# A change to a kernel

A Trainium2 kernel in raw Bass. Each change is traced through the code before it is run; then its result is given, and at the end why.

## The inputs

The reference program's inputs, by name, type and shape:

~~~text
L0_attn_x: float32 [8, 512, 128]
L0_attn_ln1_g: float32 [128]
L0_attn_ln1_b: float32 [128]
L0_attn_Wq: float32 [128, 1024]
L0_attn_Wk: float32 [128, 1024]
L0_attn_Wv: float32 [128, 1024]
L0_attn_Wo: float32 [1024, 128]
L0_attn_ln2_g: float32 [128]
L0_attn_ln2_b: float32 [128]
L0_attn_Wf1: float32 [128, 512]
L0_attn_Wf2: float32 [512, 128]
L0_ffn_gate_w: float32 [128, 8]
L0_ffn_gate_b: float32 [8]
L0_ffn_w1: float32 [8, 128, 512]
L0_ffn_b1: float32 [8, 512]
L0_ffn_w2: float32 [8, 512, 128]
L0_ffn_b2: float32 [8, 128]
~~~

## The kernel

This version passes the check below. Parts that the changes do not touch are left out, as marked.

~~~python
from contextlib import ExitStack
import concourse.bass as bass
from concourse import mybir
F32 = mybir.dt.float32
F32R = mybir.dt.float32r
BF16 = mybir.dt.bfloat16
U32 = mybir.dt.uint32
I32 = mybir.dt.int32
ALU = mybir.AluOpType
ACT = mybir.ActivationFunctionType
AX = mybir.AxisListType
# ... lines 12 to 17 stand in the diff
NF = 4
F = NF * P
E = 8
TOKENS = B * T
EPS_LN = 1e-5
EPS_DEN = 1e-6
WIDE = 2 * P
# ... lines 25 to 29 left out
YRING = 6
# ... lines 31 to 38 left out
UNITS = [(b, 0, CH) for b in range(B - 2)] + [(b, c, CH // 2) for b in (B - 2, B - 1) for c in (0, CH // 2)]
TURN = list(range(10))
BY_PE = list(range(2, 10))
READ = 8
def build(nc, x_d, ln1_g, ln1_b, wq_d, wk_d, wv_d, wo_d, ln2_g, ln2_b, wf1_d, wf2_d,
# ... lines 44 to 47 left out
    with ExitStack() as ctx:
        def sb(name, shape, dt=F32):
            return ctx.enter_context(nc.sbuf_tensor(name, shape, dt))
        def sem(name):
            return ctx.enter_context(nc.semaphore(name))
# ... lines 53 to 57 left out
        wf2 = [sb(f"wf2_{k}", [P, F], F32R) for k in ("hi", "lo")]
        w1 = [sb(f"w1_{k}", [P, E * F], F32R) for k in ("hi", "lo")]
        w2 = sb("w2", [P, E * F])
        b1_cols = sb("b1_cols", [P, E * NF])
        w1_now = [[sb(f"w1_now{n}_{k}", [P, F], F32R) for k in ("hi", "lo")] for n in range(2)]
        stage = sb("stage", [P, 2, F])
# ... lines 64 to 69 stand in the diff
        neg_half = sb("neg_half", [P, CH])
        iota_e = sb("iota_e", [P, E])
        gw = sb("gw", [P, E])
        gb = sb("gb", [P, E])
        v_aug = sb("v_aug", [P, CH * H * DV1])
        va = v_aug[:, :].rearrange("p (c h j) -> p c h j", c=CH, h=H)
        w_in = [w2[:, n * 1024:(n + 1) * 1024] for n in range(4)]
        PARTS = [(0, 0, P), (1, 0, P), (2, 0, 512), (0, P, 1024), (1, P, 1024), (2, 512, 1024)]
        hT = [[sb(f"hT{n}_{k}", [P, T], F32R) for k in ("hi", "lo")] for n in range(2)]
# ... lines 79 to 85 stand in the diff
        def take(n, back=None):
            if back is not None:
# ... lines 88 to 91 left out
        def chunks(ap):
            return ap.rearrange("p (c d) -> p c d", c=CH)
# ... lines 94 to 101 stand in the diff
        xres = chunks(take(T))
        h32 = take(T)
        g32 = [take(T)]
        behind = spot[0]
        g32 = g32 + [take(T)]
        x1_flat = take(T)
        x1 = chunks(x1_flat)
        xx1 = chunks(take(T))
# ... lines 110 to 138 left out
        mv = [sb(f"mv{n}", [P, CH, 2]) for n in range(3)]
        ve = [sb(f"ve{n}", [P, CH]) for n in range(3)]
        rstd = [sb(f"rstd{n}", [P, CH]) for n in range(3)]
# ... lines 142 to 174 left out
        tile_e = sb("tile_e", [P, TILES], I32)
        tile_r = sb("tile_r", [P, TILES], I32)
# ... lines 177 to 194 stand in the diff
        ld_wq, ld_wk, ld_wv, ld_wo, ld_cols, ld_gate, ld_w2_b1, ld_b2 = (
            sem(n) for n in ("ld_wq", "ld_wk", "ld_wv", "ld_wo", "ld_cols", "ld_gate", "ld_w2_b1", "ld_b2"))
        wof_hi, wof_lo = sem("wof_hi"), sem("wof_lo")
        ld_xln, ld_xres = sem("ld_xln"), sem("ld_xres")
        cst, cst_dve, whi, wlo, w1hi, w1lo = (sem(n) for n in ("cst", "cst_dve", "whi", "wlo", "w1hi", "w1lo"))
        q_mm, k_mm, v_mm, sc_mm, kt_mm, u_mm, o_mm, ot_mm, wo_mm = (
# ... lines 201 to 208 stand in the diff
            sem(n) for n in ("f1_mm", "yt_mm", "h2_mm", "ff1_mm", "ff2_mm", "y2_mm", "x3_mm", "gate_mm", "rank_mm"))
        h32_sb, h_hi, h_lo, x1_sb, xx_sb, h232_sb, h2_hi, h2_lo, gelu_sb, g_hi, g_lo = (
            sem(n) for n in ("h32_sb", "h_hi", "h_lo", "x1_sb", "xx_sb", "h232_sb", "h2_hi", "h2_lo", "gelu_sb",
                             "g_hi", "g_lo"))
        y2_sb, s3_sb, x3T_sb, lg_sb, lg_st, ex_sb, tp, rk, cnt_sb, rt_sb, dup_sb, x3_st, sct = (
            sem(n) for n in ("y2_sb", "s3_sb", "x3T_sb", "lg_sb", "lg_st", "ex_sb", "tp", "rk", "cnt_sb", "rt_sb", "dup_sb",
                             "x3_st", "sct"))
# ... lines 216 to 218 left out
        xt_mm, l1_mm, l2_mm, xt_hi, xt_lo, w1_now_hi, w1_now_lo, ht_a, ht_v, yb_sb, yw_sb = (
            sem(n) for n in ("xt_mm", "l1_mm", "l2_mm", "xt_hi", "xt_lo", "w1_now_hi", "w1_now_lo", "ht_a", "ht_v", "yb_sb", "yw_sb"))
        ld_x3 = sem("ld_x3")
        ld_z = [sem(f"ld_z{u}") for u in range(len(UNITS))]
        z_sum, c_sb, c_mm, c_st, c_mv, c_ve, c_r, c_nm, c_out = (
            sem(n) for n in ("z_sum", "c_sb", "c_mm", "c_st", "c_mv", "c_ve", "c_r", "c_nm", "c_out"))
# ... lines 225 to 231 stand in the diff
        PLAN_PADS = PLAN_CLASSES + 2
        PLAN_DONE = PLAN_PADS + 16
        HALF = NF // 2
# ... lines 235 to 252 left out
        def _(sp):
# ... lines 254 to 337 left out
        def _(pe):
# ... lines 339 to 342 left out
            def blk(c, n=P):
                return slice(c * n, (c + 1) * n)
            ALLT = slice(0, T)
            def turn(out, src):
                for c in range(CH):
                    mm = pe.transpose(out[:, blk(c)], src(c), ident[:, :])
                return mm
            def q_proj(par, p):
                split3(bkA[:, :], wq, blk(p), hT[par], ALLT).then_inc(q_mm, 1)
            def k_proj(par, p):
                split3(bkB[:, :], wk, blk(p), hT[par], ALLT).then_inc(k_mm, 1)
            def v_proj(par, half, c, bk=bkE):
                h, out = hT[par], bk[:, :]
                pe.matmul(out, h[0][:, blk(c)], wv[0][:, blk(half, 512)], start=True, stop=False)
                pe.matmul(out, h[1][:, blk(c)], wv[0][:, blk(half, 512)], start=False, stop=False)
                pe.matmul(out, h[0][:, blk(c)], wv[1][:, blk(half, 512)], start=False, stop=True).then_inc(v_mm, 1)
            def front_t(b):
                pe.wait_ge(ln_x[0], b + 1)
# ... lines 361 to 367 stand in the diff
                if p == 0 and g > 0:
                    pe.wait_ge(yT_sb, g // PAIRS)
                split3(bkY[:, :], wo, blk(p), oT, ALLT, first=(p == 0), last=(p == PAIRS - 1)).then_inc(wo_mm, 1)
            def y_t(b, out):
                pe.wait_ge(yT_sb, b + 1)
                turn(out, lambda c: colT[:, blk(c)]).then_inc(yt_mm, 1)
            def h2_t(b, out):
                pe.wait_ge(ln_x[1], b + 1)
                turn(out, lambda c: x1[:, c, :]).then_inc(h2_mm, 1)
            def ffn1(b, f, out):
# ... lines 378 to 389 stand in the diff
            def x3_t(b, out):
                pe.wait_ge(ln_x[2], b + 1)
                turn(out, lambda c: routed[:, c, 0, 0:D]).then_inc(x3_mm, 1)
            def gate(b, out):
                pe.wait_ge(x3T_sb, b + 1)
                for c in range(CH):
                    mm = pe.matmul(out[:, blk(c, E)], colT[:, blk(c)], gw[:, :], start=True, stop=True)
                mm.then_inc(gate_mm, 1)
            def ranks(b, out):
# ... lines 399 to 404 left out
                for c in range(CH):
                    mm = pe.matmul(out[:, CH * E:(CH + 1) * E], ones_b[:, :], chosen[:, c, :], start=(c == 0),
# ... lines 407 to 443 stand in the diff
            def a_free(g):
                pe.wait_ge(q_phi, min(g + 2, B * PAIRS))
            def b_free(g):
                pe.wait_ge(k_phi, min(g + 2, B * PAIRS))
            def step(b, p):
                g = b * PAIRS + p
# ... lines 450 to 540 stand in the diff
            pe.wait_ge(h_lo, 1)
            pe.wait_ge(wlo, 1)
            q_proj(0, 0)
            pe.wait_ge(wlo, 2)
            k_proj(0, 0)
# ... lines 546 to 552 left out
            X, L, Y, R, S = bank[0], bank[2:4], bank[5:7], bank[1], bank[7]
            def expert(t):
                return pe.value_load(tile_e[0:1, t:t + 1], min_val=0, max_val=E - 1)
            def rows_t(t):
# ... lines 557 to 560 left out
                for k in range(2):
                    mm = pe.transpose(X[:, blk(k)], xg[n][:, k, 0:D], ident[:, :])
# ... lines 563 to 573 left out
            def layer2(t):
# ... lines 575 to 578 left out
                for k in range(2):
                    for f in range(NF):
                        mm = pe.matmul(Y[t % 2][:, blk(k)], hTe[t % 2][:, f, blk(k)],
# ... lines 582 to 600 left out
            def x3_tail():
                pe.wait_ge(y2_sb, B)
                x3_t(b, R)
            def gate_tail():
                pe.wait_ge(s3_sb, B)
                gate(b, S)
# ... lines 607 to 617 stand in the diff
            pe.wait_ge(w1lo, E)
            layer1(0)
# ... lines 620 to 625 stand in the diff
            layer1(2)
            layer2(1)
            h2_t(b, S)
            rows_t(4)
# ... lines 630 to 632 left out
            rows_t(5)
            layer1(4)
# ... lines 635 to 641 stand in the diff
            y2_t(b, S)
            rows_t(7)
# ... lines 644 to 670 left out
        def _(act):
# ... lines 672 to 681 left out
            def front_high(b, par):
                act.wait_ge(h32_sb, b + 1)
                copy(hT[par][0][:, :], h32).then_inc(h_hi, 1)
# ... lines 685 to 699 left out
            def x3_copy(b, src):
                act.wait_ge(x3_mm, b + 1)
                copy(colT, src[:, :]).then_inc(x3T_sb, 1)
# ... lines 703 to 708 left out
            def ktok_copy(g):
                act.wait_ge(kt_mm, g + 1)
                copy(ktok, bkC[:, :].rearrange("p (c d) -> p c d", c=CH)).then_inc(kt_sb, 1)
            def w1_high(e):
                act.wait_ge(ld_stage[e % 2], 16 * (e // 2 + 2))
                copy(w1[0][:, e * F:(e + 1) * F], stage[:, e % 2, :]).then_inc(w1hi, 1)
            def q_exps(g):
# ... lines 716 to 719 left out
            def k_exps(g):
# ... lines 721 to 724 left out
            def v_copy(n, half, c, bk=bkE):
                act.wait_ge(v_mm, n)
                copy(va[:, c, half * 8:(half + 1) * 8, 0:DH],
                     bk[:, :].rearrange("p (h j) -> p h j", h=8)).then_inc(v_sb, 1)
            def step(b, p):
# ... lines 730 to 770 stand in the diff
                        e[t] = expert(t)
# ... lines 772 to 807 left out
            X, L, R, S = bank[0], bank[2:4], bank[1], bank[7]
# ... lines 809 to 919 left out
        def _(dve):
# ... lines 921 to 925 left out
            def low(out, whole, high):
                return dve.tensor_tensor(out, whole, f32(high), ALU.subtract)
# ... lines 928 to 944 left out
            def front_stats(b):
                dve.wait_ge(ld_xln, 16 * (b + 1))
                ln_stats(0, xln, b)
            def front_apply(b):
                ln_apply(0, lambda c: xln[:, c, :], xln, b)
            def front_low(b, par):
                dve.wait_ge(h_hi, b + 1)
                dve.wait_ge(h32_sb, b + 1)
                low(hT[par][1][:, :], h32, hT[par][0][:, :]).then_inc(h_lo, 1)
            def residual1(b, src):
                dve.wait_ge(yt_mm, b + 1)
                dve.wait_ge(ld_xres, 16 * (b + 1))
                dve.tensor_tensor(x1, bank_chunks(src), xres, ALU.add).then_inc(x1_sb, 1)
            def stats1(b):
                dve.wait_ge(x1_sb, b + 1)
                ln_stats(1, x1, b)
            def norm2(b):
                dve.wait_ge(xx_sb, b + 1)
                ln_apply(1, lambda c: x1[:, c, :], x1, b)
            def low2(b):
                dve.wait_ge(h2_hi, b + 1)
                dve.wait_ge(h232_sb, b + 1)
                low(h2T[1][:, :], h232, h2T[0][:, :]).then_inc(h2_lo, 1)
            def g_high(b, fs):
                for f in fs:
                    dve.wait_ge(gelu_sb, b * NF + f + 1)
                    dve.tensor_copy(gT[0][:, f, :], g32[f]).then_inc(g_hi, 1)
            def residual2(b, src):
                dve.wait_ge(y2_mm, b + 1)
                dve.tensor_tensor(xx1, bank_chunks(src), xx1, ALU.add).then_inc(s3_sb, 1)
# ... lines 975 to 977 left out
            def norm3(b):
                ln_apply(2, lambda c: routed[:, c, 0, 0:D], xx1, b)
# ... lines 980 to 1011 left out
            def place(b, src):
# ... lines 1013 to 1028 left out
            def q_phis(g, gp):
                dve.wait_ge(q_exp, g + 1)
                phi(qT[gp], bkA, e_q).then_inc(q_phi, 1)
            def k_phis(g, gp):
                dve.wait_ge(k_exp, g + 1)
                phi(kT[gp], bkB, e_k).then_inc(k_phi, 1)
            def ot_low(g):
                dve.wait_ge(ot_hi, g + 1)
# ... lines 1037 to 1044 stand in the diff
                    "p h (c j) -> p h c j", c=CH)
                den4 = den[:, :].rearrange("p (h c) -> p h c", h=2)
                dve.tensor_scalar(den4, o4[:, :, :, DH], EPS_DEN, None, ALU.max).then_inc(o_den, 1)
                dve.wait_ge(o_den, 2 * g + 1)
                dve.reciprocal(rden[:, :], den[:, :]).then_inc(o_den, 1)
                dve.wait_ge(o_den, 2 * g + 2)
                dve.tensor_tensor(on.rearrange("p c (h j) -> p h c j", h=2), o4[:, :, :, 0:DH],
                                  rden[:, :].rearrange("p (h c) -> p h c", h=2).unsqueeze(3).broadcast_to(
# ... lines 1053 to 1139 stand in the diff
                ins.then_inc(plan, 1)
                dve.wait_ge(plan, planned[0])
            def tiles_by_expert(rows, out):
                then(dve.tensor_tensor(gt32[:, :, :], rows[:, :].unsqueeze(2).broadcast_to([P, E, MS]),
# ... lines 1144 to 1163 left out
            def plan_full_tiles():
# ... lines 1165 to 1169 left out
            def plan_experts():
                experts_of(le, EARLY, ntc[:, :], nt[:, :])
            def plan_rows():
                rows_of(le, 0, EARLY)
                assert planned[0] == PLAN_ROWS
# ... lines 1175 to 1193 left out
            def fill_padding():
                then(dve.tensor_copy(pads[:, :, :, D].bitcast(U32), padf[:, 0:E, :]))
            def plan_padding():
                then(dve.tensor_scalar(padi[:, :], base[:, :], pcol[:, 0:1], None, ALU.add))
# ... lines 1198 to 1203 stand in the diff
            def part_low(n):
# ... lines 1205 to 1229 left out
            X, L, Y, R, S = bank[0], bank[2:4], bank[5:7], bank[1], bank[7]
# ... lines 1231 to 1271 left out
            def unit_stats(u):
                n, nth = UNITS[u][2], TURN.index(u) + 1
                rows = unit_rows(u)
                if u in BY_PE:
                    rows = unit_bank(u)
                    dve.wait_ge(c_mm, BY_PE.index(u) + 1)
                for c in range(n):
                    ins = dve.bn_stats(u_stats[:, u, c, :], rows[:, c, :])
# ... lines 1280 to 1282 left out
                for c in range(n):
                    ins = dve.bn_aggr(u_mv[:, u, c, :], u_stats[:, u, c, :])
# ... lines 1285 to 1287 left out
            def unit_shift(u):
                n = UNITS[u][2]
                dve.wait_ge(c_r, TURN.index(u) + 1)
                dve.scalar_tensor_tensor(out=u_nmr[:, u, 0:n], in0=u_mv[:, u, 0:n, 0], scalar=-1.0, in1=u_rs[:, u, 0:n],
                                         op0=ALU.mult, op1=ALU.mult).then_inc(c_nm, 1)
# ... lines 1293 to 1299 stand in the diff
            rows_lo(0)
            ot_low(g_last)
# ... lines 1302 to 1392 left out
        def _(pool):
            def count(v):
                return v if isinstance(v, int) else pool.snap(pool.to_reg(v))
            def rstds(k, i):
# ... lines 1397 to 1402 left out
                pool.tensor_tensor(rstd[k][:, :], ve[k][:, :], neg_half[:, :], ALU.pow).then_inc(ln_r[k], 1)
            def twice(b):
                nth = count(b + 1)
# ... lines 1406 to 1411 stand in the diff
                pool.wait_ge(ln_x[2], nth)
                pool.tensor_copy(routed[:, :, 1, 0:D], routed[:, :, 0, 0:D]).then_inc(dup_sb, 1)
            def g_low(b, fs):
                for f in fs:
# ... lines 1416 to 1436 left out
            then(pool.memset(ident[:, :], 0.0))
            then(pool.affine_select(out=ident[:, :], in_=ident[:, :], compare_op=ALU.not_equal, fill=1.0, base=0,
                                    pattern=[[-1, P]], channel_multiplier=1), False)
            rstds(0, 0)
# ... lines 1441 to 1446 stand in the diff
            fl = dict(allow_small_or_imprecise_dtypes=True)
# ... lines 1448 to 1463 left out
            def split_rest(n, w, src):
                pool.tensor_copy(w[0][:, :], src).then_inc(wof_hi, 1)
                pool.wait_ge(wof_hi, n + 1)
                pool.tensor_tensor(w[1][:, :], src, w[0][:, :].bitcast(F32), ALU.subtract).then_inc(wof_lo, 1)
# ... lines 1468 to 1471 left out
            def sequence(b):
                def paced(c):
                    if b > 1:
                        pool.wait_ge(sc_mm, b * PAIRS + c + 1)
# ... lines 1476 to 1497 stand in the diff
            def store(t):
                n = t % RING
# ... lines 1500 to 1552 left out
~~~

## The check

Each version is built for the chip and then run in the instruction-level simulator with its race detector on. The run must end, and the outputs must be finite and agree with the reference within bounds. A version can fail by a data race, a semaphore race, a deadlock, NaN or inf, wrong values, a read of memory that it has not written, or a refusal by the build. The simulator fills memory that was never written with NaN and refuses most reads of bytes that still belong to an earlier tile.

## Change 1, to the kernel above

~~~diff
--- before.py
+++ after.py
@@ -12,6 +12,8 @@
 P = 128
 B, T, D = 8, 512, 128
 CH = T // P
+SUB = 64
+NS = T // SUB
 H, DH = 16, 64
 PAIRS = H // 2
 DV1 = DH + 1
@@ -64,6 +66,8 @@
         b2_rows = stage[:, :, :].rearrange("p a f -> p (a f)")
         ident = sb("ident", [P, P])
         causal = sb("causal", [P, P])
+        causal_sub = sb("causal_sub", [P, SUB])
+        link = sb("link", [P, DV1 * (NS - 1)])
         before = sb("before", [P, P], BF16)
         ones_b = sb("ones_b", [P, P], BF16)
         cols = sb("cols", [P, 4])
@@ -79,7 +83,8 @@
         h2T = [sb(f"h2T_{k}", [P, T], F32R) for k in ("hi", "lo")]
         gT = [sb(f"gT_{k}", [P, NF, T], F32R) for k in ("hi", "lo")]
         oT = [sb(f"oT_{k}", [P, T], F32R) for k in ("hi", "lo")]
-        state = sb("state", [P, CH - 1, DV1])
+        state = sb("state", [P, DV1 * (NS - 1)])
+        states_by = state[:, :].rearrange("p (v j) -> p v j", j=NS - 1)
         routed = sb("routed", [P, CH, 2, ROW])
         work = sb("work", [P, WORK * T])
         spot = [0]
@@ -94,8 +99,7 @@
         qT = [take(T) for _ in range(2)]
         kT = [take(T) for _ in range(2)]
         ktok = chunks(take(T))
-        am_all = take(2 * T).rearrange("p (x s) -> p x s", s=P)
-        am = [am_all[:, h * CH:(h + 1) * CH, :] for h in range(2)]
+        am = [take(T).rearrange("p (h c s) -> p h c s", h=2, c=CH) for _ in range(2)]
         on = chunks(take(T))
         e_q, e_k = take(T), take(T)
         xln = chunks(take(T))
@@ -177,18 +181,18 @@
         padi = sb("padi", [P, E], U32)
         pcol = sb("pcol", [P, 1])
         padf = sb("padf", [P, 2 * E, 2])
-        u_stats = sb("u_stats", [P, len(UNITS), CH, 6])
-        u_mv = sb("u_mv", [P, len(UNITS), CH, 2])
-        u_ve = sb("u_ve", [P, len(UNITS), CH])
-        u_rs = sb("u_rs", [P, len(UNITS), CH])
-        u_nmr = sb("u_nmr", [P, len(UNITS), CH])
+        NU = len(UNITS) * CH
+        u_stats = state[:, 0:6 * NU].rearrange("p (u c k) -> p u c k", c=CH, k=6)
+        u_mv = state[:, 6 * NU:8 * NU].rearrange("p (u c k) -> p u c k", c=CH, k=2)
+        u_ve, u_rs, u_nmr = (state[:, n * NU:(n + 1) * NU].rearrange("p (u c) -> p u c", c=CH) for n in (8, 9, 10))
+        assert 11 * NU <= DV1 * (NS - 1)
         def ps(name, n):
             return ctx.enter_context(nc.psum_tensor(name, [P, n * 512], F32))
-        bkA, bkB, bkC = (ps(n, 1)[:, :] for n in ("bank_q", "bank_k", "bank_u"))
-        sc_banks = ps("banks_sc", 2)[:, :]
+        bkA, bkC, bkF = (ps(n, 1)[:, :] for n in ("bank_q", "bank_u", "bank_t"))
+        sc_banks = ps("banks_sc_k", 2)[:, :]
         o_banks = ps("banks_o", 2)[:, :]
         bkY = ps("bank_y", 1)[:, :]
-        bkE, bkF = sc_banks[:, 0:512], sc_banks[:, 512:1024]
+        bkE, bkB = sc_banks[:, 0:512], sc_banks[:, 512:1024]
         bkG, bkH = o_banks[:, 0:512], o_banks[:, 512:1024]
         bank = [bkA, bkB, bkC, bkE, bkF, bkG, bkH, bkY]
         ld_stage = [sem(f"ld_stage{n}") for n in range(2)]
@@ -201,8 +205,8 @@
             sem(n) for n in ("q_mm", "k_mm", "v_mm", "sc_mm", "kt_mm", "u_mm", "o_mm", "ot_mm", "wo_mm"))
         q_relu, q_exp, k_relu, k_exp, v_sb, kt_sb, ot_hi, yT_sb = (
             sem(n) for n in ("q_relu", "q_exp", "k_relu", "k_exp", "v_sb", "kt_sb", "ot_hi", "yT_sb"))
-        q_phi, k_phi, a_msk, s_part, s_sb, o_den, o_sb, ot_lo = (
-            sem(n) for n in ("q_phi", "k_phi", "a_msk", "s_part", "s_sb", "o_den", "o_sb", "ot_lo"))
+        q_phi, k_phi, a_msk, s_sb, o_den, o_sb, ot_lo = (
+            sem(n) for n in ("q_phi", "k_phi", "a_msk", "s_sb", "o_den", "o_sb", "ot_lo"))
         ln_st, ln_mv, ln_ve, ln_r, ln_x = ([sem(f"{a}{n}") for n in range(3)]
                                            for a in ("ln_st", "ln_mv", "ln_ve", "ln_r", "ln_x"))
         f1_mm, yt_mm, h2_mm, ff1_mm, ff2_mm, y2_mm, x3_mm, gate_mm, rank_mm = (
@@ -225,7 +229,7 @@
         out_st = sem("out_st")
         def x_of(b):
             return x_d[bass.ds(b, 1), :, :].rearrange("o (c p) d -> p (o c) d", p=P)
-        CST_ALL = 14
+        CST_ALL = 16
         PLAN_ROWS = 13
         PLAN_EARLY = PLAN_ROWS + 4
         PLAN_CLASSES = PLAN_EARLY + 5
@@ -361,7 +365,10 @@
                 turn(bkB, lambda c: xln[:, c, :]).then_inc(f1_mm, 1)
             def otr(g):
                 pe.wait_ge(o_sb, g + 1)
-                turn(bkF, lambda c: on[:, c, :]).then_inc(ot_mm, 1)
+                tokens = bkF.rearrange("p (q a b s) -> p q b a s", q=CH // 2, a=2, b=2)
+                for n in range(CH):
+                    mm = pe.transpose(tokens[:, n // 2, n % 2, :, :], on[:, n, :], ident[:, :])
+                mm.then_inc(ot_mm, 1)
             def wo_acc(g):
                 p = g % PAIRS
                 pe.wait_ge(ot_lo, g + 1)
@@ -378,12 +385,13 @@
                 if f == 0:
                     pe.wait_ge(h2_lo, b + 1)
                 split3(out[:, :], wf1, blk(f), h2T, ALLT).then_inc(ff1_mm, 1)
-            def ffn2(b, out):
-                for f in range(NF):
+            def ffn2(b, out, fs):
+                for f in fs:
                     pe.wait_ge(g_lo, b * NF + f + 1)
                     g = [gT[0][:, f, :], gT[1][:, f, :]]
                     mm = split3(out[:, :], wf2, blk(f), g, ALLT, first=(f == 0), last=(f == NF - 1))
-                mm.then_inc(ff2_mm, 1)
+                if fs[-1] == NF - 1:
+                    mm.then_inc(ff2_mm, 1)
             def y2_t(b, out):
                 pe.wait_ge(y2_sb, b + 1)
                 turn(out, lambda c: colT[:, blk(c)]).then_inc(y2_mm, 1)
@@ -407,37 +415,61 @@
                                    stop=(c == CH - 1))
                 mm.then_inc(rank_mm, 1)
             HEADS = [slice(h * DH, (h + 1) * DH) for h in range(2)]
-            def columns(g):
-                b, p = g // PAIRS, g % PAIRS
+            def place_of(j):
+                return HEADS[j // 2 % 2], blk(2 * (j // 4) + j % 2, DV1)
+            columns = bkC[:, 0:DV1 * (NS - 1)].rearrange("p (v j) -> p v j", j=NS - 1)
+            def own_column(g, c, r, h):
+                return pe.matmul(columns[HEADS[h], :, 2 * c + r], ktok[HEADS[r], c, HEADS[h]],
+                                 va[HEADS[r], c, 2 * (g % PAIRS) + h, :], start=True, stop=True)
+            def inner(g, c, r, h, first=False):
+                rows, cols_ = place_of(2 * c + r)
+                pe.matmul((bkG, bkH)[h][rows, cols_], am[g % 2][HEADS[r], h, c, :],
+                          va[HEADS[r], c, 2 * (g % PAIRS) + h, :], start=first, stop=False)
+            def first_half(g):
                 pe.wait_ge(kt_sb, g + 1)
-                pe.wait_ge(v_sb, 2 * CH * b + (CH if p < PAIRS // 2 else 2 * CH))
-                for c in range(CH - 1):
-                    for h, hs in enumerate(HEADS):
-                        mm = pe.matmul(bkC[hs, blk(c, DV1)], ktok[:, c, hs],
-                                       va[:, c, 2 * p + h, :], start=True, stop=True)
-                mm.then_inc(u_mm, 1)
-                pe.wait_ge(a_msk, g + 1)
-                for c in range(CH):
-                    for h in range(2):
-                        for rows in HEADS:
-                            pe.matmul((bkG, bkH)[h][rows, blk(c, DV1)], am[h][:, c, rows],
-                                      va[:, c, 2 * p + h, :], start=(c == 0), stop=False)
+                for c in (0, 2):
+                    own_column(g, c, 0, 0)
+                    inner(g, c, 1, 0, c == 0)
+                    own_column(g, c, 0, 1)
+                    inner(g, c + 1, 1, 0, c == 0)
+                    own_column(g, c + 1, 0, 0)
+                    inner(g, c, 1, 1, c == 0)
+                    own_column(g, c + 1, 0, 1)
+                    inner(g, c + 1, 1, 1, c == 0)
+            def second_half(g):
+                inner(g, 0, 0, 0)
+                own_column(g, 0, 1, 0)
+                inner(g, 1, 0, 0)
+                own_column(g, 0, 1, 1)
+                inner(g, 0, 0, 1)
+                own_column(g, 1, 1, 0)
+                inner(g, 1, 0, 1)
+                own_column(g, 1, 1, 1)
+                inner(g, 2, 0, 0)
+                own_column(g, 2, 1, 0)
+                inner(g, 3, 0, 0)
+                own_column(g, 2, 1, 1).then_inc(u_mm, 1)
+                inner(g, 2, 0, 1)
+                inner(g, 3, 0, 1)
             def across(g):
                 cur = g % 2
                 pe.wait_ge(s_sb, g + 1)
-                for c in range(1, CH):
-                    for n, rows in enumerate(HEADS):
+                for pair in ((1, 2), (4, 3), (5, 6), (7,)):
+                    for j in pair:
+                        rows, cols_ = place_of(j)
                         for h, hs in enumerate(HEADS):
-                            mm = pe.matmul((bkG, bkH)[h][rows, blk(c, DV1)], qT[cur][hs, blk(2 * c + n, DH)],
-                                           state[hs, c - 1, :], start=False, stop=(c == CH - 1))
+                            mm = pe.matmul((bkG, bkH)[h][rows, cols_], qT[cur][hs, blk(j, SUB)], states_by[hs, :, j - 1],
+                                           start=False, stop=(j >= NS - 2))
                 mm.then_inc(o_mm, 1)
             def scores(g):
                 cur = g % 2
+                pe.wait_ge(k_phi, g + 1)
+                pe.wait_ge(v_sb, min(CH + g, 2 * CH * B))
                 for c in range(CH):
-                    for n, rows in enumerate(HEADS):
+                    for r, rows in enumerate(HEADS):
                         for h, hs in enumerate(HEADS):
-                            mm = pe.matmul((bkE, bkF)[h][rows, blk(c)], kT[cur][hs, blk(2 * c + n, DH)],
-                                           qT[cur][hs, blk(c)], start=True, stop=True)
+                            mm = pe.matmul((bkE, bkB)[h][rows, blk(c, SUB)], kT[cur][hs, blk(2 * c + r, SUB)],
+                                           qT[cur][hs, blk(2 * c + r, SUB)], start=True, stop=True)
                 mm.then_inc(sc_mm, 1)
             def keys_t(g):
                 turn(bkC, lambda c: kT[g % 2][:, blk(c)]).then_inc(kt_mm, 1)
@@ -450,91 +482,150 @@
                 first, last = b == 0, b == B - 1
                 nxt = g + 1 < B * PAIRS
                 npar, np_ = (g + 1) // PAIRS % 2, (g + 1) % PAIRS
-                if g > 0:
-                    columns(g - 1)
-                    if p == 2 and not first:
-                        a_free(g - 1)
-                        y_t(b - 1, bkA)
-                    if p == 3 and not last:
-                        b_free(g - 1)
-                        front_t(b + 1)
-                    across(g - 1)
-                pe.wait_ge(q_phi, g + 1)
-                pe.wait_ge(k_phi, g + 1)
-                pe.wait_ge(v_sb, min(CH + g, 2 * CH * B))
-                if g > 1:
-                    pe.wait_ge(ot_lo, g - 1)
-                if p == 4 and not first:
-                    pe.wait_ge(gelu_sb, b * NF)
-                scores(g)
-                if p != 3:
-                    keys_t(g)
-                if not first:
-                    if p == 3:
-                        h2_t(b - 1, bkC)
-                    if p == 5:
-                        y2_t(b - 1, bkB)
-                    if p == 6:
-                        x3_t(b - 1, bkB)
-                if p == 1 and g > 1:
-                    wo_acc(g - 2)
-                if nxt:
-                    a_read = {2: [(x1_sb, b)], 5: [(y2_sb, b)], 7: [(lg_sb, b)]}.get(p, [])
-                    if p == 0 and b > 1:
-                        a_read = [(cnt_sb, b)]
-                    for what, count in a_read:
-                        if not first:
-                            pe.wait_ge(what, count)
+                def q_next():
                     if g == 0:
                         pe.wait_ge(wlo, 5)
-                    q_proj(npar, np_)
-                if p in (5, 6):
-                    wo_acc(g - 2)
-                if nxt:
-                    if p == 3 and not last:
-                        pe.wait_ge(h32_sb, b + 2)
-                    b_read = {5: [(s3_sb, b)], 6: [(x3T_sb, b)]}.get(p, [])
-                    for what, count in b_read:
-                        if not first:
-                            pe.wait_ge(what, count)
-                    k_proj(npar, np_)
-                if g == 2:
-                    pe.wait_ge(wof_lo, 1)
-                if g > 1 and p not in (1, 5, 6):
-                    wo_acc(g - 2)
-                if p == 3:
+                    if nxt:
+                        q_proj(npar, np_)
+                def k_next():
+                    if nxt:
+                        pe.wait_ge(a_msk, g + 1)
+                        k_proj(npar, np_)
+                def v_next():
+                    if g == 0:
+                        pe.wait_ge(wlo, 6)
+                    if p < CH:
+                        v_proj(b % 2, 1, p)
+                    elif not last:
+                        pe.wait_ge(h_lo, b + 2)
+                        v_proj(1 - b % 2, 0, p - CH)
+                def across_last():
+                    if g > 0:
+                        across(g - 1)
+                def wo_two_back():
+                    if g == 2:
+                        pe.wait_ge(wof_lo, 1)
+                    if g > 1:
+                        wo_acc(g - 2)
+                def otr_last():
+                    if g > 0:
+                        otr(g - 1)
+                def t_free():
+                    pe.wait_ge(ot_lo, g - 1)
+                def attention():
+                    q_next()
+                    k_next()
+                    across_last()
+                    keys_t(g)
+                    wo_two_back()
+                    v_next()
+                    otr_last()
+                if p == 2 and not first:
+                    a_free(g - 1)
+                    y_t(b - 1, bkA)
+                if g > 0:
+                    first_half(g - 1)
+                if p == 4:
+                    wo_two_back()
+                    second_half(g - 1)
+                    a_free(g - 1)
                     if not first:
-                        pe.wait_ge(h232_sb, b)
+                        pe.wait_ge(gelu_sb, (b - 1) * NF + 1)
+                    q_next()
+                    if not first:
+                        pe.wait_ge(gelu_sb, (b - 1) * NF + 3)
+                    scores(g)
+                elif p == 3 and not last:
+                    b_free(g - 1)
+                    front_t(b + 1)
+                    second_half(g - 1)
+                    pe.wait_ge(h32_sb, b + 2)
+                    scores(g)
+                else:
+                    scores(g)
+                    if g > 0:
+                        second_half(g - 1)
+                if p == 0:
+                    if b > 1:
+                        t_free()
+                        ranks(b - 2, bkF)
+                    q_next()
+                    k_next()
+                    across_last()
                     keys_t(g)
-                pe.wait_ge(a_msk, g + 1)
-                if g == 0:
-                    pe.wait_ge(wlo, 6)
-                if p < CH:
-                    v_proj(b % 2, 1, p)
-                elif not last:
-                    pe.wait_ge(h_lo, b + 2)
-                    v_proj(1 - b % 2, 0, p - CH)
-                if g > 0:
-                    otr(g - 1)
-                if not first:
-                    if p == 3:
+                    wo_two_back()
+                    v_next()
+                    if b > 1:
+                        pe.wait_ge(cnt_sb, b)
+                    otr_last()
+                elif p == 4:
+                    across_last()
+                    keys_t(g)
+                    k_next()
+                    v_next()
+                    if first:
+                        otr_last()
+                    else:
                         a_free(g)
-                        ffn1(b - 1, 0, bkA)
-                        b_free(g)
-                        ffn1(b - 1, 1, bkB)
-                        pe.wait_ge(v_sb, CH + g + 1)
-                        ffn1(b - 1, 2, bkE)
-                        pe.wait_ge(ot_lo, g)
-                        ffn1(b - 1, 3, bkF)
-                    if p == 4:
-                        a_free(g)
-                        ffn2(b - 1, bkA)
-                    if p == 6:
-                        a_free(g)
-                        gate(b - 1, bkA)
-                    if p == 7:
-                        a_free(g)
-                        ranks(b - 1, bkA)
+                        ffn2(b - 1, bkA, (0, 1))
+                        otr_last()
+                        ffn2(b - 1, bkA, (2, 3))
+                elif first or p == 1:
+                    attention()
+                elif p == 2:
+                    pe.wait_ge(x1_sb, b)
+                    attention()
+                elif p == 3:
+                    q_next()
+                    across_last()
+                    k_next()
+                    v_next()
+                    h2_t(b - 1, bkC)
+                    wo_two_back()
+                    otr_last()
+                    pe.wait_ge(h232_sb, b)
+                    keys_t(g)
+                    a_free(g)
+                    ffn1(b - 1, 0, bkA)
+                    b_free(g)
+                    ffn1(b - 1, 1, bkB)
+                    pe.wait_ge(v_sb, CH + g + 1)
+                    ffn1(b - 1, 2, bkE)
+                    pe.wait_ge(ot_lo, g)
+                    ffn1(b - 1, 3, bkF)
+                elif p == 5:
+                    t_free()
+                    y2_t(b - 1, bkF)
+                    q_next()
+                    across_last()
+                    k_next()
+                    wo_two_back()
+                    keys_t(g)
+                    v_next()
+                    pe.wait_ge(s3_sb, b)
+                    otr_last()
+                elif p == 6:
+                    q_next()
+                    k_next()
+                    v_next()
+                    across_last()
+                    keys_t(g)
+                    t_free()
+                    x3_t(b - 1, bkF)
+                    wo_two_back()
+                    pe.wait_ge(x3T_sb, b)
+                    otr_last()
+                    a_free(g)
+                    gate(b - 1, bkA)
+                else:
+                    wo_two_back()
+                    k_next()
+                    pe.wait_ge(lg_sb, b)
+                    q_next()
+                    across_last()
+                    keys_t(g)
+                    v_next()
+                    otr_last()
             pe.wait_ge(cst, 2)
             front_t(0)
             pe.wait_ge(cst, CST_ALL)
@@ -607,11 +698,13 @@
             pe.wait_ge(plan, PLAN_ROWS)
             e = {0: expert(0)}
             g_last = B * PAIRS - 1
-            columns(g_last)
+            pe.wait_ge(a_msk, g_last + 1)
+            first_half(g_last)
+            rows_t(0)
+            second_half(g_last)
+            ranks(B - 2, bkB)
             wo_acc(g_last - 1)
             across(g_last)
-            pe.wait_ge(cnt_sb, B)
-            rows_t(0)
             otr(g_last)
             rows_t(1)
             pe.wait_ge(ld_w2_b1, 32)
@@ -620,6 +713,7 @@
             wo_acc(g_last)
             rows_t(2)
             layer1(1)
+            pe.wait_ge(cnt_sb, B)
             y_t(b, R)
             layer2(0)
             rows_t(3)
@@ -635,7 +729,7 @@
             ffn1_last()
             layer2(3)
             pe.wait_ge(gelu_sb, b * NF + 2)
-            ffn2(b, R)
+            ffn2(b, R, range(NF))
             rows_t(6)
             layer1(5)
             layer2(4)
@@ -730,41 +824,40 @@
                 g = b * PAIRS + p
                 first, last = b == 0, b == B - 1
                 nxt = g + 1 < B * PAIRS
+                if p == 3 and not last:
+                    front_scale(b + 1, True)
+                    front_high(b + 1, 1 - b % 2)
                 if not first:
                     if p == 4:
                         gelus(b - 1, range(NF), (bkA, bkB, bkE, bkF))
                         exp_table()
                     if p == 5:
                         y2_copy(b - 1, bkA)
-                    if p == 6:
-                        x3_copy(b - 1, bkB)
                     if p == 7:
                         gate_exp(b - 1)
-                if p == 3 and not last:
-                    front_scale(b + 1, True)
-                    front_high(b + 1, 1 - b % 2)
-                if p != 3:
-                    ktok_copy(g)
+                if nxt:
+                    q_exps(g + 1)
+                    k_exps(g + 1)
                 if p == 1 and not first:
                     y_copy(b - 1)
                 if p == 3 and not first:
                     scale2(b - 1, bkC)
-                if nxt:
-                    q_exps(g + 1)
-                if p == 3 and not first:
                     h2_copy(b - 1)
-                if nxt:
-                    k_exps(g + 1)
+                late_keys = p == 3 and not first or p in (6, 7)
+                if not late_keys:
+                    ktok_copy(g)
+                if p == 2:
+                    w1_high(b)
                 if p < CH:
                     v_copy(g + CH + 1, 1, p)
                 elif not last:
                     v_copy(g + CH + 1, 0, p - CH)
+                if p == 6 and not first:
+                    x3_copy(b - 1, bkF)
+                if late_keys:
+                    ktok_copy(g)
                 if g > 0:
                     ot_high(g - 1)
-                if p == 2:
-                    w1_high(b)
-                if p == 3:
-                    ktok_copy(g)
                 if last and p >= CH:
                     act.wait_ge(plan, PLAN_ROWS)
                     for t in (2 * (p - CH), 2 * (p - CH) + 1):
@@ -1037,8 +1130,10 @@
                 low(oT[1][:, :], bkF[:, :], oT[0][:, :]).then_inc(ot_lo, 1)
             def mask(g):
                 dve.wait_ge(sc_mm, g + 1)
-                dve.tensor_tensor(am_all, sc_banks.rearrange("p (x s) -> p x s", s=P),
-                                  causal[:, :].unsqueeze(1).broadcast_to([P, 2 * CH, P]), ALU.mult).then_inc(a_msk, 1)
+                dve.tensor_tensor(am[g % 2],
+                                  sc_banks.rearrange("p (h c s) -> p h c s", h=2, s=SUB)[:, :, 0:CH, :],
+                                  causal_sub[:, :].unsqueeze(1).unsqueeze(1).broadcast_to([P, 2, CH, SUB]), ALU.mult
+                                  ).then_inc(a_msk, 1)
             def normalise(g):
                 dve.wait_ge(o_mm, g + 1)
                 o4 = o_banks.rearrange("p (h x) -> p h x", h=2)[:, :, 0:CH * DV1].rearrange(
@@ -1053,87 +1148,104 @@
                                       [P, 2, CH, DH]), ALU.mult).then_inc(o_sb, 1)
             def states(g):
                 dve.wait_ge(u_mm, g + 1)
-                for c in range(CH - 1):
-                    u = bkC[:, c * DV1:(c + 1) * DV1]
-                    if c == 0:
-                        ins = dve.tensor_copy(state[:, 0, :], u)
-                    else:
-                        ins = dve.tensor_tensor(state[:, c, :], u, state[:, c - 1, :], ALU.add)
-                    if c < CH - 2:
-                        ins.then_inc(s_part, 1)
-                        dve.wait_ge(s_part, 2 * g + c + 1)
-                ins.then_inc(s_sb, 1)
-            def w1_low(e):
-                dve.wait_ge(w1hi, e + 1)
-                low(w1[1][:, e * F:(e + 1) * F], stage[:, e % 2, :], w1[0][:, e * F:(e + 1) * F]).then_inc(w1lo, 1)
+                dve.tensor_tensor_scan(state[:, :], link[:, :], bkC[:, 0:DV1 * (NS - 1)], 0.0, ALU.mult, ALU.add
+                                       ).then_inc(s_sb, 1)
             def step(b, p):
                 g = b * PAIRS + p
                 first, last = b == 0, b == B - 1
                 nxt = g + 1 < B * PAIRS
-                if g > 0:
-                    states(g - 1)
-                if g > 1 and p != 4:
-                    ot_low(g - 2)
-                if not first:
-                    if p == 0 and b > 1:
-                        place(b - 2, bkA)
-                    if p == 2:
-                        residual1(b - 1, bkA)
-                    if p == 3:
-                        norm2(b - 1)
-                    if p == 4:
-                        g_high(b - 1, (0, 1))
-                    if p == 6:
-                        norm3(b - 1)
-                    if p == 7:
-                        logits(b - 1, bkA)
-                if g > 0:
-                    normalise(g - 1)
-                mask(g)
-                if last:
-                    if p == 0:
-                        plan_full_tiles()
-                    if p == 1:
-                        plan_experts()
-                    if p == 3:
-                        plan_rows()
-                    if p >= CH:
+                def states_last():
+                    if g > 0:
+                        states(g - 1)
+                def low_two_back():
+                    if g > 1:
+                        ot_low(g - 2)
+                def normalise_last():
+                    if g > 0:
+                        normalise(g - 1)
+                def q_next():
+                    if nxt:
+                        q_phis(g + 1, (g + 1) % 2)
+                def k_next():
+                    if nxt:
+                        k_phis(g + 1, (g + 1) % 2)
+                def mask_here():
+                    mask(g)
+                    if last and p >= CH:
                         for t in (2 * (p - CH), 2 * (p - CH) + 1):
                             e[t] = expert(t)
-                    if p == 6:
+                if p == 2:
+                    if not first:
+                        residual1(b - 1, bkA)
+                    mask_here()
+                    states_last()
+                    low_two_back()
+                    normalise_last()
+                    q_next()
+                    k_next()
+                    if not first:
+                        stats1(b - 1)
+                elif p == 3:
+                    states_last()
+                    mask_here()
+                    if not first:
+                        norm2(b - 1)
+                    low_two_back()
+                    normalise_last()
+                    if not first:
+                        low2(b - 1)
+                    q_next()
+                    k_next()
+                    ot_low(g - 1)
+                    if not last:
+                        front_low(b + 1, 1 - b % 2)
+                    if last:
+                        plan_rows()
+                elif p == 4:
+                    if not first:
+                        g_high(b - 1, (0, 1))
+                    states_last()
+                    mask_here()
+                    if not first:
+                        g_high(b - 1, (2, 3))
+                    dve.wait_ge(o_mm, g)
+                    q_next()
+                    normalise_last()
+                    if not first and b + 2 < B:
+                        front_stats(b + 2)
+                    k_next()
+                elif p == 6:
+                    mask_here()
+                    states_last()
+                    low_two_back()
+                    normalise_last()
+                    q_next()
+                    k_next()
+                    if last:
                         plan_bounds()
-                if not first:
-                    if p == 5:
-                        residual2(b - 1, bkB)
+                else:
+                    low_two_back()
+                    if p == 7 and not first:
+                        logits(b - 1, bkA)
+                    mask_here()
+                    states_last()
+                    if p == 0 and b > 1:
+                        place(b - 2, bkF)
+                    if p == 5 and not first:
+                        residual2(b - 1, bkF)
+                    if p == 7 and not first:
+                        top2(b - 1)
+                    normalise_last()
+                    q_next()
+                    k_next()
+                    if p == 5 and not first:
                         stats2(b - 1)
-                    if p == 7:
-                        top2(b - 1)
-                    if p == 2:
-                        stats1(b - 1)
-                    if p == 4:
-                        g_high(b - 1, (2, 3))
-                if p == 0 and first:
-                    front_stats(1)
-                if p == 4 and first:
-                    w1_low(b)
-                if p == 5 and first:
-                    front_stats(2)
-                if p == 1 and not last:
-                    front_apply(b + 1)
-                if nxt:
-                    q_phis(g + 1, (g + 1) % 2)
-                if p == 3 and not first:
-                    low2(b - 1)
-                if nxt:
-                    k_phis(g + 1, (g + 1) % 2)
-                if p == 3 and not last:
-                    front_low(b + 1, 1 - b % 2)
-                if p == 3:
-                    ot_low(g - 1)
-                if p == 4 and not first:
-                    w1_low(b)
-                    if b + 2 < B:
-                        front_stats(b + 2)
+                    if first and p in (0, 5):
+                        front_stats(1 if p == 0 else 2)
+                    if last and p == 0:
+                        plan_full_tiles()
+                    if last and p == 1:
+                        plan_experts()
             planned = [0]
             def then(ins):
                 planned[0] += 1
@@ -1198,6 +1310,9 @@
                 assert planned[0] == PLAN_PADS, planned
             dve.memset(start[:, 2 * E:2 * E + 1], 0.0)
             dve.memset(probe[:, :], 0.0)
+            links = link[:, :].rearrange("p (v j) -> p v j", j=NS - 1)
+            dve.memset(links[:, :, 0:1], 0.0)
+            dve.memset(links[:, :, 1:NS - 1], 1.0)
             dve.memset(neg_half[:, :], -0.5).then_inc(nh_set, 1)
             dve.memset(den[:, :], 1.0).then_inc(cnt_sb, 1)
             dve.memset(va[:, :, :, DH:DV1], 1.0).then_inc(cst_dve, 1)
@@ -1293,7 +1408,7 @@
             g_last = B * PAIRS - 1
             ot_low(g_last - 1)
             states(g_last)
-            place(B - 2, bkA)
+            place(B - 2, bkB)
             normalise(g_last)
             dve.wait_ge(w1lo, E)
             w1_stage(0)
@@ -1406,6 +1521,16 @@
                 apart(pool)
                 pool.wait_ge(x1_sb, nth)
                 pool.tensor_tensor(xx1, x1, xres, ALU.add).then_inc(xx_sb, 1)
+            def apply(k, out, src, i):
+                pool.wait_ge(ln_r[k], i + 1)
+                for c in range(CH):
+                    ins = pool.tensor_scalar(out(c), src[:, c, :], mv[k][:, c, 0:1], rstd[k][:, c:c + 1],
+                                             ALU.subtract, ALU.mult)
+                ins.then_inc(ln_x[k], 1)
+            def w1_low(e):
+                pool.wait_ge(w1hi, e + 1)
+                pool.tensor_tensor(w1[1][:, e * F:(e + 1) * F], stage[:, e % 2, :],
+                                   w1[0][:, e * F:(e + 1) * F].bitcast(F32), ALU.subtract).then_inc(w1lo, 1)
             def duplicate(b):
                 nth = count(b + 1)
                 apart(pool)
@@ -1441,6 +1566,9 @@
             then(pool.memset(causal[:, :], 1.0))
             then(pool.affine_select(out=causal[:, :], in_=causal[:, :], compare_op=ALU.is_ge, fill=0.0, base=0,
                                     pattern=[[1, P]], channel_multiplier=-1), False)
+            pool.wait_ge(cst, n[0])
+            then(pool.tensor_copy(causal_sub[0:SUB, :], causal[0:SUB, 0:SUB]))
+            then(pool.tensor_copy(causal_sub[SUB:P, :], causal[SUB:P, SUB:P]))
             then(pool.memset(ones_b[:, :], 1.0))
             then(pool.affine_select(out=before[:, :], in_=ones_b[:, :], compare_op=ALU.is_gt, fill=0.0, base=0,
                                     pattern=[[1, P]], channel_multiplier=-1), False)
@@ -1476,22 +1604,27 @@
                         scatter_chunk(b - 2, c)
                 paced(0)
                 paced(1)
+                if b == 0:
+                    rstds(0, 1)
+                    pool.wait_ge(ld_stage[1], 16)
+                    split_rest(2, wf2, stage[:, 1, :])
+                if b + 1 < B:
+                    apply(0, lambda c: xln[:, c, :], xln, b + 1)
+                if b > 0:
+                    twice(b - 1)
+                paced(2)
+                w1_low(b)
                 if b > 0:
                     rstds(1, b - 1)
-                    twice(b - 1)
-                paced(2)
                 paced(3)
                 if b > 0:
                     g_low(b - 1, range(NF))
-                else:
-                    rstds(0, 1)
-                    pool.wait_ge(ld_stage[1], 16)
-                    split_rest(2, wf2, stage[:, 1, :])
                 if b + 2 < B:
                     rstds(0, b + 2)
                 if b > 0:
                     routed_free(b - 1)
                     rstds(2, b - 1)
+                    apply(2, lambda c: routed[:, c, 0, 0:D], xx1, b - 1)
                     duplicate(b - 1)
             for b in range(B):
                 sequence(b)
~~~

### Trace

**Step 1. Hunks in order.**
- Constants: `SUB=64`, `NS=8`.
- New SBUF: `causal_sub` [128,64], `link` [128,455].
- `state` grows from 195 to 455 floats and gains the view `states_by`.
- `am` becomes two takes of T, used by `g % 2`.
- `u_stats` to `u_nmr` become views of `state`.
- PSUM: `bkB` moves into `sc_banks`; `bkF` gets its own bank.
- `s_part` is dropped and `CST_ALL` goes from 14 to 16.
- `otr` writes permuted token blocks; `ffn2` takes `fs`.
- `columns` is split into `first_half` and `second_half`; `across` and `scores` work on 64-token blocks.
- The PE, ACT and DVE steps are reordered. `y2_t`, `x3_t` and `ranks` use `bkF` in the steps.
- Tail: `rows_t(0)` is early, `ranks(B - 2, bkB)` is added, and the `cnt_sb` wait moves.
- DVE: 64-wide mask, scan for states, `links` memsets.
- Pool: `apply`, `w1_low`, two copies into `causal_sub`, new order in `sequence`.

**Step 2. Space.** PSUM holds 3+2+2+1 = 8 banks. The `am` takes total 2T, as before. `NU` = 10*4 = 40 and 11*40 = 440 <= 455. SBUF gains 260+64+455-440 = 339 floats, 1356 bytes a partition. The total cannot be formed.

**Step 3. Arithmetic of the blocks.** For j = 2c+r, `place_of` gives row half c%2 and column block 2*(c//2)+r. j=0..3 give (0,0),(0,1),(1,0),(1,1); j=7 gives (1,3). In `otr`, chunk n holds q=n//2, b=n%2, with a as the partition half. The token is 256q+128a+64b+s, exactly `(q a b s)`. The output is 2x64 against 128 input rows; the element counts agree. Whether the builder wants equal ranks is not printed.

`scores` puts keys of block 2c+r on rows `HEADS[r]`, matching `va[HEADS[r], c]`. `causal_sub` copies both diagonal 64x64 squares, so both halves keep s >= p.

**Step 4. Are all states formed?** `first_half` makes columns 0,2,4,6; `second_half` makes 1,3,5. All seven precede `own_column(g, 2, 1, 1).then_inc(u_mm, 1)`; matmuls complete in program order. The scan runs over v-major data with link 0 at j=0 and 1 after it, so each v restarts. Column j-1 sums blocks 0..j-1, which `across` uses. The scan has one PSUM and one SBUF input, which is legal. All 128 partitions of `bkC[:, 0:455]` are written by h=0 and h=1.

**Step 5. Written bits.** In bank G, `first_half` starts j=1 (low rows) and j=3 (high rows), clearing each pair of quadrants once; bank H likewise. Later inners use start=False into clear columns and overwrite; `across` then adds. The columns in `bkC` use start=True throughout and accumulate nothing. For stop, j>=6 touches only the high rows (6//2=3, 7//2=3), so the low rows, ending at j=5, never get stop. The PSUM page says `last_mm` has no observable effect and a synchronised partial read is allowed. This is harmless unless the builder counts stops, which is not shown.

**Step 6. Row tiles in one bank.** Two row tiles writing one bank and quadrant together would collide. In `first_half`, columns use row tile 0 into C while inners use tile 1 into G/H. `second_half` swaps them. `scores` or other full work usually sits between; at p=3 `front_t` does, except in the last batch, at p=4 `wo_acc` when g>1, in the tail `rows_t(0)`. `scores` and `across` send h=0 to one bank and h=1 to the other. Before `across` come `q_next`, `k_next`, or `wo_acc` in the tail. At g=63, p=7, `q_next` and `k_next` issue nothing, but `wo_two_back` comes between `second_half` and `across`. No adjacent pair shares a bank and quadrant from two row tiles.

**Step 7. bkB shared by scores and k.** `scores(g)` waits `k_phi` g+1, so K(g) has been read. `k_proj(g+1)` follows `pe.wait_ge(a_msk, g + 1)`. `front_t` at p=3 has `b_free(g - 1)`, and the earlier `a_msk` g wait covers mask(g-1); `h32_sb` b+2 precedes `scores`. `bkE` is guarded by `v_sb` 4+g, which matches 4 prologue copies plus one per step. `v_proj` follows `k_next`; at g=63 neither runs.

**Step 8. q without its own wait.** `q_next` usually has no `a_free`. `scores` waits `k_phi` g+1, and each DVE branch runs `q_phis` before `k_phis` on a FIFO queue. At p=4 `q_next` precedes `scores`, but `a_free(g - 1)` and `gelu_sb` +1 precede it. `bkE` and `bkB` are covered by gelu +3.

**Step 9. bkF.** At p=0, b=2, g=16: `t_free` waits `ot_lo` 15; DVE issues `ot_low(14)` first. `ranks(0)` follows, `place(0)` raises `cnt_sb` to 2, then `otr(15)` is free. p=5 uses `s3_sb`, p=6 `x3T_sb`. At p=4, `otr` comes after only `g_lo` +2; could gelu 3 still read `bkF`? `a_free(g)` needs `q_phi` g+2, hence `q_exps(g+1)`, which ACT issues after all four gelus. Closed.

**Step 10. Buffers.** qT[(g+1)%2] was read by `across(g-1)`; DVE waits `o_mm` g through normalise, or explicitly at p=4. kT's old reader, `keys_t(g-1)`, precedes `u_mm` g. `am[g%2]` was read by inners g-2, before `o_mm` g-1. O banks are refilled after `otr(g-2)` waited `o_sb`. `va` halves are replaced after `second_half` of their last pair.

**Step 11. Cycles, b middle.** p=2: y_t, residual1, x1_sb, q. p=3: front_t needs Pool `apply(0)`, which sits before `paced(2)`, so it needs only scores of step 1. norm2 needs `rstds(1)`, after `paced(2)` and `w1_low(b)`; `w1_high(b)` is in ACT step 2. ACT step 3 is scale2, h2_copy, v_copy, ktok, ot_high, and PE issues v, h2, otr, keys: no circle. p=4: DVE waits `o_mm` g, and PE runs across before `ffn2`. p=6: x3_t follows v and keys. p=7: logits precede the mask, PE needs `lg_sb` only after `k_next`, and `scores` does not depend on it.

b=0: `rstds(0, 1)` precedes `apply`, and stats(1) is in DVE step 0. b=7: plan calls keep their order.

**Step 12. Pool.** `apply` has fp32 SBUF scalars and waits `ln_r`. `mv[0]` is rewritten only once the next x has loaded, after `front_t` waited `ln_x[0]`, provided the unseen load waits `f1_mm`. `apply(2)` follows `routed_free`. `causal_sub` follows `pool.wait_ge(cst, n[0])`; two extra increments make 16. Hard-coded `cst` waits above 2 in omitted lines are not visible.

**Step 13. Tail.** `a_msk` 64 precedes `first_half`. `rows_t(0)` uses bkA, cleared by `lg_sb`. `ranks(6)` in bkB is read by `place(6)`, and `y_t(b, R)` follows `cnt_sb` 8. `rows_t(0)` now precedes `ranks(6)`; if its gather needed place(6) this would hang, but that code is omitted and the plan was fixed at step 3 of the last batch. `state` views are refilled after normalise waited `o_mm` 64.

**Step 14. Weighing.** No printed line shows a fault. The riskiest new access is `scores` and `k_proj` sharing `bkB`, closed by `pe.wait_ge(a_msk, g + 1)` and `pe.wait_ge(k_phi, g + 1)`. Remaining risks are a hidden dependence of `rows_t(0)` and a builder check on the transpose shape. A pass is expected.

Verdict before the run: it passes the check (chance of passing: 75 in 100).

### Result

The version failed with a data race.

~~~text
PsumBankConflict: PSUM bank conflict (core 0): PE WRITE(banks_o) and the earlier PE WRITE(banks_o) both use PSUM bank 5, partitions 0-31, and nothing orders them: the earlier instruction is PE instruction #61 and engine PE is only synchronized with PE instructions through #51. PSUM collision: two Tensor Engine matmuls from different row tiles (stationary operands at SBUF partitions 64 and 0, tiling mode 64x64) write the same PSUM bank quadrant (partitions 0-63 and 0-63) without ordering. The PE array runs different row tiles of one tiling mode concurrently; on trn2 this is NRT error 1004 (PSUM_COLLISION) at 4 or more fp32 columns per matmul and silently wrong sums at 1-2 columns.
Prior Instruction I-934 :  PE Matmult out=[dt.float32@banks_o_set+195:[[1024, 64], [1, 65]]] in=[dt.float32@v_aug_set+268320:[[4160, 64], [1, 65]], dt.float32@work_set+625280:[[9728, 64], [1, 64]]] start_tensor_calc=False stop_tensor_calc=False tile_size=(64, 64) tile_position=(64, 0) 
Current Instruction I-959 :  PE Matmult out=[dt.float32@banks_o_set:[[1024, 64], [1, 65]]] in=[dt.float32@v_aug_set:[[4160, 64], [1, 65]], dt.float32@work_set+2560:[[9728, 64], [1, 64]]] start_tensor_calc=False stop_tensor_calc=False tile_size=(64, 64) tile_position=(0, 0) 
~~~

## Trying a fix

Instruction #61 (I-934) is `inner(0, 2, 1, 0)` of `first_half`: stationary rows from partition 64, output column 195, j=5. I-959 is `inner(0, 0, 0, 0)` of `second_half`: rows from partition 0, column 0. Both write bank G, partitions 0-63. At step g=1 only `scores(1)` lies between, itself in 64x64 tiles, so the two row tiles may run together. Its waits cover PE only through #51, before `first_half`. Splitting `columns` by r set this off; step 6 wrongly took `scores` for a separator. `bkC` has the same slip, and `u_mm` omits the last two bank H inners before `across` uses tile 64. Completion of each half must be awaited; a semaphore inside the halves serves every step order, and `u_mm` moves to the last inner.

~~~diff
--- before.py
+++ after.py
@@ -228,4 +228,5 @@
             sem(n) for n in ("z_sum", "c_sb", "c_mm", "c_st", "c_mv", "c_ve", "c_r", "c_nm", "c_out"))
         out_st = sem("out_st")
+        half_mm = sem("half_mm")
         def x_of(b):
             return x_d[bass.ds(b, 1), :, :].rearrange("o (c p) d -> p (o c) d", p=P)
@@ -424,5 +425,5 @@
             def inner(g, c, r, h, first=False):
                 rows, cols_ = place_of(2 * c + r)
-                pe.matmul((bkG, bkH)[h][rows, cols_], am[g % 2][HEADS[r], h, c, :],
+                return pe.matmul((bkG, bkH)[h][rows, cols_], am[g % 2][HEADS[r], h, c, :],
                           va[HEADS[r], c, 2 * (g % PAIRS) + h, :], start=first, stop=False)
             def first_half(g):
@@ -436,6 +437,8 @@
                     inner(g, c, 1, 1, c == 0)
                     own_column(g, c + 1, 0, 1)
-                    inner(g, c + 1, 1, 1, c == 0)
+                    mm = inner(g, c + 1, 1, 1, c == 0)
+                mm.then_inc(half_mm, 1)
             def second_half(g):
+                pe.wait_ge(half_mm, g + 1)
                 inner(g, 0, 0, 0)
                 own_column(g, 0, 1, 0)
@@ -449,7 +452,7 @@
                 own_column(g, 2, 1, 0)
                 inner(g, 3, 0, 0)
-                own_column(g, 2, 1, 1).then_inc(u_mm, 1)
+                own_column(g, 2, 1, 1)
                 inner(g, 2, 0, 1)
-                inner(g, 3, 0, 1)
+                inner(g, 3, 0, 1).then_inc(u_mm, 1)
             def across(g):
                 cur = g % 2
~~~

`half_mm` rises once per `first_half`, on its last matmul, and `second_half(g)` waits for g + 1, so no later row tile meets an unfinished one in banks G, H or C. `u_mm` keeps its count, and `s_sb` now covers every inner before `across`. The new semaphore takes the place of the dropped `s_part`. No cycle arises, since each increment precedes its wait on PE. A later fault hidden by this early stop, perhaps in the tail, remains the main risk. Chance of passing: 77 in 100.

The patched version stopped with an error in the simulator.

~~~text
RuntimeError: I-994: start=False matmul into banks_o outside an open accumulation group in that PSUM bank (none started, already stopped, or the data belongs to another group): missing start=True?
~~~

### A second try, on top of the first

The run passes the pair I-934 and I-959 without a conflict, so the first fault is gone there and one that it hid now shows. With the added wait, `second_half(0)` takes I-960 to I-973. If `split3` issues three matmuls, q, the `a_msk` wait, k and the `s_sb` wait end at I-981, and `across` starts at I-982. Counting two heads through j = 1, 2, 4, 3, 5, 6 makes I-994 the j=7, h=0 matmul. By `place_of`, j=2, 3, 6, 7 lie on the high rows and j=1, 4, 5 on the low rows. `stop=(j >= NS - 2)` therefore closes the high group at j=6, before j=7, and never closes the low one. Stop belongs on the last matmul of each half, j=5 and j=7.

~~~diff
--- before.py
+++ after.py
@@ -463,5 +463,5 @@
                         for h, hs in enumerate(HEADS):
                             mm = pe.matmul((bkG, bkH)[h][rows, cols_], qT[cur][hs, blk(j, SUB)], states_by[hs, :, j - 1],
-                                           start=False, stop=(j >= NS - 2))
+                                           start=False, stop=(j in (NS - 3, NS - 1)))
                 mm.then_inc(o_mm, 1)
             def scores(g):
~~~

In each head's bank, j=5 is the last write to the low rows and j=7 the last to the high rows, so each group stays open until its final matmul and is closed before `normalise` reads it. No sum, count or order changes, and the tail uses the same `across`. The run stopped at the first `across`, so later steps, the scan and the tail have yet to be exercised; a further hidden fault is the remaining risk. Chance of passing: 77 in 100.

The patched version passed the check.

The run confirms `half_mm` and the two stops together; nothing was run on a chip. It does not show by itself that moving `u_mm` was needed; the code does, since at step g=1 no other wait before `across` covers those two inners. "only `scores(1)` lies between" is false: six matmuls of `first_half` do too. That the scan had "yet to be exercised" is false as well: `across` waits for `s_sb`, so the first scan had run before I-994. The count to I-994 guesses at left-out `split3`. By the PSUM page, the stop edit changes nothing on a chip.

## Why change 1 failed

The PSUM page gives the rule: different row tiles of one tiling mode may not write one bank quadrant without synchronisation by software. Before the change, the inner products contracted over all 128 partitions, so they did not alternate between 64-row tiles, and `across` kept each head's row tile in its own bank.

The page reports error 1004 for real overlap, but whether this pair overlaps with twenty-two other matmuls in between is unclear.

The second rule is the simulator's, from its message: for matmuls like the ones in this kernel, `start=False` needs an accumulation group still open in that PSUM bank, so stop belongs on the last matmul of each group. The old `across` set it at the last chunk, which held one matmul for each row half and head. The new order gives the high rows of each head two matmuls at j >= 6 and the low rows none.

The trace in hindsight. Step 6 went wrong. It named the hazard, saw that `second_half` swaps the row tiles, and closed on "No adjacent pair shares a bank and quadrant from two row tiles". Adjacency was the wrong test, and `scores` was counted with "full work" though its matmuls run in 64-row tiles as well.

Listing the waits would have shown it. After `first_half` come `pe.wait_ge(k_phi, g + 1)` and the `v_sb` wait, neither fed by those inners. In the failing version `second_half` has no wait at all; the patched version gives it one.

Step 4's completion in program order covers what precedes a signalled matmul. It does not prevent two row tiles from running together.

Step 5 saw that the low rows never get stop, but called this harmless "unless the builder counts stops". It put j=6 and j=7 both on the high rows and did not ask what follows the stop at j=6. The simulator does follow the groups. Step 14's "No printed line shows a fault" is therefore false.

To carry over. When a matmul is split into row tiles of one tiling mode, pair every two writes to one PSUM bank quadrant from different row tiles and find a semaphore wait or an explicit drain covering the earlier one. Matmuls of the same tiling mode issued between them are neither. Then find anew which matmul is the last of each accumulation group, and put stop there.
